# A change to a kernel

A Trainium2 kernel in Tile. Each change is traced through the code before it is run; then its result is given, and at the end why.

## The kernel

This version passes the check below. Lines that stand in the diff are not repeated here, as marked.

~~~python
from contextlib import ExitStack
import concourse.bass as bass
import concourse.tile as tile
from concourse import mybir
from concourse.masks import make_identity
from concourse._compat import with_exitstack
F32 = mybir.dt.float32
FR = mybir.dt.float32r
AF = mybir.ActivationFunctionType
ALU = mybir.AluOpType
ET = mybir.EngineType
AX = mybir.AxisListType
PSUM = bass.MemoryType.PSUM
X_A11, X_A12, X_A22, X_S1, X_S2, X_S3, X_S4 = range(7)
W_B11, W_B22, W_B21, W_T1, W_T2, W_T3, W_T4 = range(7)
PROD = {
    1: (X_A11, W_B11),
    2: (X_A12, W_B21),
    3: (X_S4, W_B22),
    4: (X_A22, W_T4),
    5: (X_S1, W_T1),
    6: (X_S2, W_T2),
    7: (X_S3, W_T3),
}
@with_exitstack
def kernel_body(
    ctx: ExitStack,
    tc: tile.TileContext,
    x: bass.AP,
    cx: bass.AP,
    Wq: bass.AP,
    bq: bass.AP,
    Wk: bass.AP,
    bk: bass.AP,
    Wv: bass.AP,
    bv: bass.AP,
    w_router: bass.AP,
    w_gating: bass.AP,
    w_gate: bass.AP,
    w_up: bass.AP,
    w_down: bass.AP,
    out: bass.AP,
):
    nc = tc.nc
    P = 128
    B, TQ, D = x.shape
    TK = cx.shape[1]
    E, _, FF = w_gate.shape
    KC = D // P
    NJ = FF // (2 * P)
    NT = B * TQ
    KT = 125
    NK = TK // KT
    G = 4
    GT = G * TQ
    NH = 2
    HT = NT // NH
    HB = B // NH
    N = HT // 2
    NTT = HT // P
    SCALE = 1.0 / 16.0
    EPS = 1e-5
# ... lines 63 to 78 stand in the diff
        n = 1
        for s in shape[1:]:
            n *= s
        v = t[: shape[0], :n]
# ... lines 83 to 89 stand in the diff
    make_identity(nc, ident)
    nhalf = cpool.tile([P, G], F32, name="nhalf")
# ... lines 92 to 129 stand in the diff
        nc.scalar.dma_start(wn[:, 0], Wq.rearrange("(c p) d -> p c d", p=P))
        nc.sync.dma_start(wn[:, 1], Wk.rearrange("(c p) d -> p c d", p=P))
        row(b_b[:, 0], bq)
# ... lines 133 to 144 stand in the diff
        for s in range(2):
            for j in range(KC):
                ps = psa([P, D], f"ps_w{s}{j}")
                for i in range(KC):
                    nc.tensor.transpose(
                        ps[:, i * P : (i + 1) * P], wn[:, s, i, j * P : (j + 1) * P], ident
                    )
                nc.scalar.copy(wT[:, s, j, :], ps)
    def join_weights():
        for i in range(KC):
            ps = psa([P, D], f"ps_m{i}")
            for j in range(KC):
                nc.tensor.matmul(
                    ps, wT[:, 0, j, i * P : (i + 1) * P], wT[:, 1, j, :],
                    start=(j == 0), stop=(j == KC - 1),
# ... lines 160 to 166 stand in the diff
                op0=ALU.mult, op1=ALU.add, accum_out=r_sb[:, i : i + 1],
            )
        nc.vector.tensor_tensor_reduce(
            out=junk, in0=b_b[:, 1], in1=b_b[:, 0], scale=1.0, scalar=0.0,
            op0=ALU.mult, op1=ALU.add, accum_out=bqk_b,
        )
    def join_key_bias():
        ps = psa([P, D], "ps_vb")
        for j in range(KC):
            nc.tensor.matmul(
                ps, bkb[:, j, :], wT[:, 0, j, :], start=(j == 0), stop=(j == KC - 1)
            )
        nc.vector.tensor_copy(v_b, ps)
    qkT = {}
    cs = {}
    def attn_group(g):
        xt = xg[g]
        st = spool.tile([TQ, G, nc.vector.BN_STATS_DIM], F32, tag="st4", name=f"sta{g}", bufs=2)
        mv = spool.tile([TQ, G, nc.vector.BN_AGGR_DIM], F32, tag="mv4", name=f"mva{g}", bufs=2)
# ... lines 186 to 219 stand in the diff
                    ps, m_sb[:, k, m * P : (m + 1) * P], xnT[:, k, :],
                    start=(k == 0), stop=(k == KC - 1),
                )
# ... lines 223 to 286 stand in the diff
                nc.tensor.matmul(
# ... lines 288 to 306 stand in the diff
        t0 = b * TQ
        while t0 < (b + 1) * TQ:
            tt, p0 = divmod(t0, P)
            n = min(P - p0, (b + 1) * TQ - t0)
            nc.sync.dma_start(acc[tt][p0 : p0 + n, :], x1[t0 - b * TQ : t0 - b * TQ + n, :])
            t0 += n
        st = spool.tile([TQ, nc.vector.BN_STATS_DIM], F32, tag="st1", name=f"stb{b}")
        mv = spool.tile([TQ, nc.vector.BN_AGGR_DIM], F32, tag="mv1", name=f"mvb{b}")
        nc.vector.bn_stats(st, x1)
        nc.vector.bn_aggr(mv, st)
# ... lines 317 to 375 stand in the diff
        nc.vector.reduce_sum(ps_, pr, axis=AX.X)
        nc.vector.tensor_scalar_add(ps_, ps_, 1e-9)
        nc.vector.reciprocal(ps_, ps_)
# ... lines 379 to 445 stand in the diff
        opening = t // 2 not in bk_
        if opening:
            gather(t // 2)
            bk_[t // 2] = psum(f"D{t // 2}", f"pd{h}_{e}_{t // 2}")
# ... lines 450 to 456 stand in the diff
            done.setdefault(t // 2, []).append((h, e, t, pd))
    def gather(bank, aside=False):
        if len(done.get(bank, ())) < min(2, NTT - 2 * bank):
            return
        for h, e, t, pd in done.pop(bank):
# ... lines 462 to 468 stand in the diff
                nc.vector.scalar_tensor_tensor(
                    acc[tt], pd, w, acc[tt], op0=ALU.mult, op1=ALU.add
                )
        if e == E - 1:
            t0 = (h * NTT + 2 * bank) * P
            a = accs[h, bank]
            nc.sync.dma_start(
# ... lines 476 to 485 stand in the diff
    def unwritten(d):
        n, _, _, fi, t = d[:5]
        halves = ((0,), (0, 1), (1,))[(t > 2) + (t > 3)]
        return n == newest[0] and any(f"hlo{T}{1 - fi}" in carry for T in halves)
    newest = [None]
    owed = [0]
    def fill(k, old_only=False):
        owed[0] += k
        while owed[0] and len(downs) > KEEP and not unwritten(downs[0]) and not (
            old_only and downs[0][0] == newest[0]
        ):
            down_group()
            owed[0] -= 1
# ... lines 499 to 508 stand in the diff
    def finish(*names):
        for name in names:
            if name in carry:
                carry.pop(name)()
    def parts(hid, blk):
        T, F = blk
        return [t[:, T * N : (T + 1) * N] for t in hid[F]]
    def keep_hidden(hid, blk):
        hi, lo = parts(hid, blk)
        s = sg[blk]
        nc.scalar.copy(hi, s)
        carry["hlo%d%d" % blk] = lambda: nc.vector.tensor_sub(lo, s, f(hi))
    def put_off(hid, blk, src):
        s = sg[blk]
        hi, lo = parts(hid, blk)
        carry["hf%d%d" % blk] = lambda: nc.vector.tensor_mul(s, s, src)
# ... lines 525 to 628 stand in the diff
        else:
            carry["silu01"] = lambda: silu(n, (0, 1), c12)
        if up:
            T_OF = (range(0, 3), range(4, NTT), range(3, 4))
            order = [(0, t) for t in T_OF[0]]
            order += [(1, t) for t in T_OF[1]]
            order += [(0, t) for t in T_OF[1]] + [(0, 3)]
            order += [(1, t) for t in T_OF[0]] + [(1, 3)]
            if n == len(steps) - 1:
                order.append(order.pop(order.index((0, NTT - 1))))
            seen = set()
# ... lines 640 to 679 stand in the diff
    nc.vector.tensor_copy(bkb, bk_c.unsqueeze(2).to_broadcast([P, KC, P]))
    join_biases()
    turn_weights()
    join_weights()
    go(groups[0], 2)
    batch(0, 2)
    go(groups[0], 2)
    join_key_bias()
    nc.scalar.copy(wv_hi, wv)
    nc.gpsimd.tensor_sub(wv_lo, wv, f(wv_hi))
    batch(1, 2)
    go(groups[0], 2)
    groups[1] = attn_group(1)
    go(groups[1], 3)
    batch(2, 2)
    batch(0)
# ... lines 696 to 805 stand in the diff
    "L0_ffn_w_down",
]
_OUTS = [((16, 112, 256), "float32")]
def kernel(**inputs):
    import numpy as _np
    import concourse.bacc as _bacc
    import concourse.tile as _tile
    from concourse import mybir as _mybir
    from concourse.bass_utils import run_bass_kernel_spmd as _run
    nc = _bacc.Bacc("TRN2", target_bir_lowering=False, num_devices=1)
    arrays, args = {}, []
    for name in _INS:
        a = _np.ascontiguousarray(inputs[name])
        arrays[f"in_{name}_dram"] = a
        args.append(
            nc.dram_tensor(
                f"in_{name}_dram", a.shape, _mybir.dt.from_np(a.dtype), kind="ExternalInput"
            ).ap()
        )
    for i, (shape, dtype) in enumerate(_OUTS):
        dt = _mybir.dt.from_np(_np.dtype(dtype))
        args.append(nc.dram_tensor(f"out_{i}_dram", shape, dt, kind="ExternalOutput").ap())
    with _tile.TileContext(nc) as tc:
        kernel_body(tc, *args)
    r = _run(nc, [arrays], core_ids=[0])
    got = tuple(r.results[0][f"out_{i}_dram"] for i in range(len(_OUTS)))
    return got[0]
~~~

## The check

Each version is built for the chip and then run in the instruction-level simulator with its race detector on. The run must end, and the outputs must be finite and agree with the reference within bounds. A version can fail by a data race, a semaphore race, a deadlock, NaN or inf, wrong values, a read of memory that it has not written, or a refusal by the build. The simulator fills memory that was never written with NaN and refuses most reads of bytes that still belong to an earlier tile. Tile gives a tile its slot at its first write; tiles of one tag take their slots in the order in which the code first writes them, while other ready work may be reordered; a deadlock over slots is found when the kernel is built.

## Change 1, to the kernel above

~~~diff
--- before.py
+++ after.py
@@ -63,16 +63,16 @@
     out_f = out.rearrange("b t d -> (b t) d")
     cpool = ctx.enter_context(tc.tile_pool(name="const", bufs=1))
     fpool = ctx.enter_context(tc.tile_pool(name="ffn", bufs=2))
-    apool = ctx.enter_context(tc.tile_pool(name="attn", bufs=2))
     spool = ctx.enter_context(tc.tile_pool(name="small", bufs=3))
     pspool = ctx.enter_context(tc.tile_pool(name="ps", bufs=1, space=PSUM))
+    ctx.enter_context(tc.manual_schedule(engines={ET.PE, ET.DVE, ET.Activation, ET.Pool}))
+    V, GP = nc.vector, nc.gpsimd
     PASSES = ((0, 0), (0, 1), (1, 0))
     def f(t):
         return t.bitcast(F32)
     def psum(tag, name):
         return pspool.tile([P, 512], F32, tag=tag, name=name)
-    TAGS_ALL = ["a", "A", "B", "C", "D0", "D1", "D2", "D3"]
-    tags = {"list": TAGS_ALL, "n": 0}
+    tags = {"list": ["A", "B", "C", "E", "D0", "D1", "D2", "D3"], "n": 0}
     def psa(shape, name):
         t = psum(tags["list"][tags["n"] % len(tags["list"])], name)
         tags["n"] += 1
@@ -83,7 +83,10 @@
         if len(shape) == 3:
             v = v.rearrange("p (a b) -> p a b", a=shape[1])
         return v
-    zero = fpool.tile([P, 256], F32, tag="y", name="zero", bufs=3)
+    BUFS = {"w": 8, "d": 4, "hhi": 4, "hlo": 4, "s": 11, "v1": 2, "raw": 3, "rawd": 2, "tt": 2, "y": 3}
+    def buf(tag, shape, name, dtype=F32):
+        return fpool.tile(shape, dtype, tag=tag, name=name, bufs=BUFS[tag])
+    zero = buf("y", [P, 256], "zero")
     nc.vector.memset(zero, 0.0)
     zero = zero.bitcast(mybir.dt.bfloat16)
     ident = cpool.tile([P, P], F32, name="ident")
@@ -92,38 +95,51 @@
     nc.vector.memset(nhalf, -0.5)
     warm = cpool.tile([P, G], F32, name="warm")
     nc.scalar.activation(warm, nhalf, AF.Exp)
-    xs_hi = [cpool.tile([P, N], FR, name=f"xs_hi{i}") for i in range(7)]
-    xs_lo = [cpool.tile([P, N], FR, name=f"xs_lo{i}") for i in range(7)]
-    x1T = cpool.tile([P, KC, HT], F32, name="x1T")
+    xs_hi = [[cpool.tile([P, N], FR, name=f"xs_hi{h}{i}") for i in range(7)] for h in range(NH)]
+    xs_lo = [[cpool.tile([P, N], FR, name=f"xs_lo{h}{i}") for i in range(7)] for h in range(NH)]
     pairs = [(h, b, min(2, NTT - 2 * b)) for h in range(NH) for b in range((NTT + 1) // 2)]
     accs = {(h, b): cpool.tile([P, n, D], F32, name=f"acc{h}{b}") for h, b, n in pairs}
     acc = [accs[h, b][:, i, :] for h, b, n in pairs for i in range(n)]
     cw = cpool.tile([P, NT // P, E], F32, name="cw")
-    wv_hi = cpool.tile([P, KC, D], FR, name="wv_hi")
-    wv_lo = cpool.tile([P, KC, D], FR, name="wv_lo")
-    m_sb = cpool.tile([P, KC, D], F32, name="m_sb")
     r_sb = cpool.tile([P, KC], F32, name="r_sb")
-    bv_b = cpool.tile([P, D], F32, name="bv_b")
-    v_b = cpool.tile([P, D], F32, name="v_b")
     bqk_b = cpool.tile([P, 1], F32, name="bqk_b")
     wr = cpool.tile([P, KC, 2 * E], F32, name="wr")
+    WF = 2 * 7 * P
+    wide = [buf("w", [P, WF], f"wide{i}") for i in range(7)]
+    qk_b = [wide[0][:, i * KC * GT : (i + 1) * KC * GT] for i in range(2)]
+    xnT_b = wide[1][:, : KC * GT]
+    x1_b = [wide[1][:TQ, KC * GT + i * D : KC * GT + (i + 1) * D] for i in range(3)]
+    xg_b = [wide[2 + i][:TQ, : G * D] for i in range(3)]
+    ctx_b = [wide[2 + i][:KT, G * D : G * D + NK * D] for i in range(3)]
+    x1T = [wide[5 + h].rearrange("p (k t) -> p k t", k=KC) for h in range(NH)]
+    wn = buf("d", [P, 2, KC, D], "wn")
+    wT = buf("d", [P, 2, KC, D], "wT")
+    wv_b = buf("d", [P, 2, KC, D], "wv_b", FR)
+    wv_hi, wv_lo = wv_b[:, 0], wv_b[:, 1]
+    mix = buf("d", [P, 4, D], "mix")
+    m_sb, bv_b, v_b = mix[:, :KC], mix[:, KC], mix[:, KC + 1]
+    b_b = buf("rawd", [P, 2, D], "b_b")
+    wv = buf("rawd", [P, KC, D], "wv")
+    bk_c = spool.tile([P, KC], F32, tag="bk_c", name="bk_c", bufs=1)
+    junk = cpool.tile([P, D], F32, name="junk")
+    bkb = buf("y", [P, D], "bkb").rearrange("p (k q) -> p k q", k=KC)
     xg = {}
     ctxs = {}
     def load_x(g):
-        t = apool.tile([TQ, G, D], F32, tag="xg", name=f"xg{g}", bufs=3)
+        t = xg_b[g % 3].rearrange("t (b d) -> t b d", b=G)
         nc.sync.dma_start(t, x[g * G : (g + 1) * G].rearrange("b t d -> t b d"))
         xg[g] = t
-    def load_ctx(b, pool=apool, tag="ctx", bufs=2):
-        t = pool.tile([KT, NK, D], F32, tag=tag, name=f"ctx{b}", bufs=bufs)
-        nc.sync.dma_start(t, cx[b].rearrange("(c p) d -> p c d", p=KT))
+    CB = 11
+    def load_ctx(b):
+        i = b % CB
+        if i < 8:
+            t = buf(("hhi", "hlo")[i % 2], [KT, NK, D], f"ctx{b}")
+        else:
+            t = ctx_b[i - 8].rearrange("p (c d) -> p c d", c=NK)
+        src = cx[b].rearrange("(p c) d -> p c d", c=NK)
+        nc.sync.dma_start(t[:TQ], src[:TQ])
+        nc.sync.dma_start(t[TQ:], src[TQ:])
         ctxs[b] = t
-    wn = fpool.tile([P, 2, KC, D], F32, tag="hhi", name="wn", bufs=4)
-    wT = fpool.tile([P, 2, KC, D], F32, tag="hlo", name="wT", bufs=4)
-    bk_c = spool.tile([P, KC], F32, tag="bk_c", name="bk_c", bufs=1)
-    b_b = fpool.tile([P, 2, D], F32, tag="dhi", name="b_b", bufs=2)
-    bkb = fpool.tile([P, D], F32, tag="y", name="bkb", bufs=3)
-    bkb = bkb.rearrange("p (k q) -> p k q", k=KC)
-    wv = fpool.tile([P, KC, D], F32, tag="rawd", name="wv", bufs=2)
     def load_weights():
         def row(t, v):
             nc.sync.dma_start(t, v.rearrange("(o d) -> o d", o=1).to_broadcast([P, D]))
@@ -133,12 +149,12 @@
         with nc.allow_non_contiguous_dma(reason="bias columns"):
             nc.sync.dma_start(bk_c, bk.rearrange("(c p) -> p c", p=P))
         row(b_b[:, 1], bk)
-        ctx_early(0)
-        ctx_early(1)
+        load_ctx(0)
+        load_ctx(1)
         row(bv_b, bv)
-        ctx_early(2)
+        load_ctx(2)
         nc.sync.dma_start(wv, Wv.rearrange("(c p) d -> p c d", p=P))
-        ctx_early(3)
+        load_ctx(3)
         nc.sync.dma_start(wr[:, :, :E], w_router.rearrange("(c p) e -> p c e", p=P))
         nc.sync.dma_start(wr[:, :, E:], w_gating.rearrange("(c p) e -> p c e", p=P))
     def turn_weights():
@@ -160,7 +176,6 @@
                 )
             nc.scalar.copy(m_sb[:, i, :], ps)
     def join_biases():
-        junk = apool.tile([P, D], F32, tag="junk", name="junkb", bufs=1)
         for i in range(KC):
             nc.vector.tensor_tensor_reduce(
                 out=junk, in0=wn[:, 1, i, :], in1=b_b[:, 0], scale=1.0, scalar=0.0,
@@ -186,34 +201,34 @@
         rs = spool.tile([TQ, G], F32, tag="rs4", name=f"rsa{g}", bufs=2)
         for i in range(G):
             if i % 2 == 0:
-                yield "rest", 1
+                yield
             nc.vector.bn_stats(st[:, i, :], xt[:, i, :])
             nc.vector.bn_aggr(mv[:, i, :], st[:, i, :])
         nc.vector.tensor_scalar_add(rs, mv[:, :, 1], EPS)
         nc.gpsimd.tensor_tensor(rs, rs, nhalf[:TQ, :G], op=ALU.pow)
-        xn = apool.tile([TQ, G, D], F32, tag="xn", name=f"xn{g}", bufs=1)
+        xn2 = [buf("tt", [TQ, 2, D], f"xn{g}_{i}") for i in range(2)]
+        xn = [xn2[i // 2][:, i % 2, :] for i in range(G)]
         for i in range(G):
             if i % 2 == 0:
-                yield "rest", 1
+                yield
             nc.vector.tensor_scalar(
-                xn[:, i, :], xt[:, i, :], mv[:, i, 0:1], rs[:, i : i + 1],
+                xn[i], xt[:, i, :], mv[:, i, 0:1], rs[:, i : i + 1],
                 op0=ALU.subtract, op1=ALU.mult,
             )
             nc.gpsimd.tensor_add(xt[:, i, :], xt[:, i, :], bv_b[:TQ])
-        xnT = apool.tile([P, KC, GT], F32, tag="xnT", name=f"xnT{g}", bufs=1)
+        xnT = xnT_b.rearrange("p (k t) -> p k t", k=KC)
         c = spool.tile([TQ, G], F32, tag="c", name=f"c{g}", bufs=2)
-        junk = apool.tile([TQ, D], F32, tag="junk", name=f"junk{g}", bufs=1)
         for k in range(KC):
-            yield "end", None
+            yield
             ps = psa([P, GT], f"ps_xT{g}_{k}")
             for i in range(G):
                 nc.tensor.transpose(
-                    ps[:, i * TQ : (i + 1) * TQ], xn[:, i, k * P : (k + 1) * P], ident[:TQ, :TQ]
+                    ps[:, i * TQ : (i + 1) * TQ], xn[i][:, k * P : (k + 1) * P], ident[:TQ, :TQ]
                 )
             nc.scalar.copy(xnT[:, k, :], ps)
-        qk = apool.tile([P, KC, GT], F32, tag="qkT", name=f"qkT{g}")
+        qk = qk_b[g % 2].rearrange("p (k t) -> p k t", k=KC)
         for m in range(KC):
-            yield "end", None
+            yield
             ps = psa([P, GT], f"ps_qk{g}_{m}")
             for k in range(KC):
                 nc.tensor.matmul(
@@ -223,64 +238,50 @@
             nc.scalar.activation(qk[:, m, :], ps, AF.Identity, bias=r_sb[:, m : m + 1])
             for i in range(2 * m, 2 * m + 2):
                 nc.vector.tensor_tensor_reduce(
-                    out=junk, in0=xn[:, i, :], in1=v_b[:TQ], scale=1.0, scalar=0.0,
+                    out=junk[:TQ], in0=xn[i], in1=v_b[:TQ], scale=1.0, scalar=0.0,
                     op0=ALU.mult, op1=ALU.add, accum_out=c[:, i : i + 1],
                 )
         nc.vector.tensor_scalar(c, c, bqk_b[:TQ], None, op0=ALU.add)
         cs[g] = c
         qkT[g] = qk
-    def attn_batch(b, spread):
+    def attn_batch(b):
         g, i = divmod(b, G)
         ct = ctxs[b]
-        if spread:
-            t = apool.tile([P, KC, TK], F32, tag="ctT", name=f"ctT{b}", bufs=1)
-            ctT = [t[:, k, :] for k in range(KC)]
-        else:
-            ctT = [tmp("s", f"ctT{b}_{k}", 11)[:, :TK] for k in range(KC)]
+        ctT = [buf("s", [P, TK], f"ctT{b}_{k}") for k in range(KC)]
         for k in range(KC):
-            yield (("end", 1), ("mid", 0))[k]
             ps = psa([P, TK], f"ps_cT{b}_{k}")
             for c in range(NK):
                 nc.tensor.transpose(
                     ps[:, c * KT : (c + 1) * KT], ct[:, c, k * P : (k + 1) * P], ident[:KT, :KT]
                 )
             nc.scalar.copy(ctT[k], ps)
-        yield "end", 0
-        while g not in qkT:
-            yield "end", 0
+            yield
         sc = psa([TQ, TK], f"ps_s{b}")
         for k in range(KC):
             nc.tensor.matmul(
                 sc, qkT[g][:, k, i * TQ : (i + 1) * TQ], ctT[k],
                 start=(k == 0), stop=(k == KC - 1),
             )
-        if spread:
-            yield "head", 1
         mx = spool.tile([TQ, 1], F32, tag="mx", name=f"mx{b}")
         nc.vector.reduce_max(mx, sc, axis=AX.X)
         cb = cs[g][:, i : i + 1]
         nc.vector.tensor_scalar(mx, mx, cb, None, op0=ALU.add)
         nb = spool.tile([TQ, 1], F32, tag="nb", name=f"nb{b}")
         nc.vector.tensor_scalar(nb, cb, mx, SCALE, op0=ALU.subtract, op1=ALU.mult)
-        yield "act", 1
-        p = apool.tile([TQ, TK], F32, tag="p", name=f"p{b}")
+        yield
+        p = buf("s", [TQ, TK], f"p{b}")
         l = spool.tile([TQ, 1], F32, tag="l", name=f"l{b}")
         nc.scalar.activation(p, sc, AF.Exp, bias=nb, scale=SCALE, accum_out=l)
-        if spread:
-            nc.scalar.activation(warm, nhalf, AF.Silu)
-        yield "end", 1
-        pT = apool.tile([KT, NK, TQ], F32, tag="pT", name=f"pT{b}")
+        yield
+        pT = buf("s", [KT, NK, TQ], f"pT{b}")
         ps = psa([KT, NK, TQ], f"ps_pT{b}")
         for c in range(NK):
             nc.tensor.transpose(ps[:, c, :], p[:, c * KT : (c + 1) * KT], ident[:TQ, :TQ])
-        if spread:
-            yield "act", 0
         nc.scalar.copy(pT, ps)
         rl = spool.tile([TQ, 1], F32, tag="rl", name=f"rl{b}")
         nc.vector.reciprocal(rl, l)
-        yield "mid", 0
-        aT_hi = apool.tile([P, KC, TQ], FR, tag="aT_hi", name=f"aTh{b}", bufs=1)
-        aT_lo = apool.tile([P, KC, TQ], FR, tag="aT_lo", name=f"aTl{b}", bufs=1)
+        yield
+        aT = buf("v1", [P, 2, KC, TQ], f"aT{b}", FR)
         ps = psa([P, KC, TQ], f"ps_aT{b}")
         for k in range(KC):
             for c in range(NK):
@@ -288,19 +289,17 @@
                     ps[:, k, :], ct[:, c, k * P : (k + 1) * P], pT[:, c, :],
                     start=(c == 0), stop=(c == NK - 1),
                 )
-        nc.scalar.copy(aT_hi, ps)
-        nc.vector.tensor_sub(aT_lo, ps, f(aT_hi))
-        yield "end", 1
+        nc.scalar.copy(aT[:, 0], ps)
+        nc.vector.tensor_sub(aT[:, 1], ps, f(aT[:, 0]))
+        yield
         po = psa([TQ, D], f"ps_o{b}")
         for k in range(KC):
             for s, (a, w) in enumerate(PASSES):
                 nc.tensor.matmul(
-                    po, (aT_hi, aT_lo)[a][:, k, :], (wv_hi, wv_lo)[w][:, k, :],
+                    po, aT[:, a, k, :], (wv_hi, wv_lo)[w][:, k, :],
                     start=(k == 0 and s == 0), stop=(k == KC - 1 and s == 2),
                 )
-        if spread or b >= HB:
-            yield "rest", 0
-        x1 = apool.tile([TQ, D], F32, tag="x1", name=f"x1_{b}", bufs=2)
+        x1 = x1_b[b % 3]
         nc.vector.scalar_tensor_tensor(
             x1, po, rl, xg[g][:, i, :], op0=ALU.mult, op1=ALU.add
         )
@@ -317,59 +316,63 @@
         rs = spool.tile([TQ, 1], F32, tag="rs1", name=f"rsb{b}")
         nc.vector.tensor_scalar_add(rs, mv[:, 1:2], EPS)
         nc.gpsimd.tensor_tensor(rs, rs, nhalf[:TQ, :1], op=ALU.pow)
-        yield "tail", 0
-        x1n = apool.tile([TQ, D], F32, tag="x1n", name=f"x1n{b}", bufs=2)
+        yield
+        x1n = buf("y", [TQ, D], f"x1n{b}")
         nc.vector.tensor_scalar(x1n, x1, mv[:, 0:1], rs, op0=ALU.subtract, op1=ALU.mult)
-        yield "mid", 1
+        yield
         ps = psa([P, KC, TQ], f"ps_x1T{b}")
         for k in range(KC):
             nc.tensor.transpose(ps[:, k, :], x1n[:, k * P : (k + 1) * P], ident[:TQ, :TQ])
-        cols = slice((b % HB) * TQ, (b % HB + 1) * TQ)
-        nc.scalar.copy(x1T[:, :, cols], ps)
-    def blocks_of_x(c0, c1):
-        return [x1T[:, k, s * N + c0 : s * N + c1] for s in range(2) for k in range(KC)]
-    def split_x(i, src, c0, c1, eng):
-        nc.scalar.copy(xs_hi[i][:, c0:c1], src)
-        eng.tensor_sub(xs_lo[i][:, c0:c1], src, f(xs_hi[i][:, c0:c1]))
-    def logits(ps, *tiles):
-        for j in tiles:
+        h, at = divmod(b, HB)
+        nc.scalar.copy(x1T[h][:, :, at * TQ : (at + 1) * TQ], ps)
+        yield
+    def blocks_of_x(h, c0, c1):
+        return [x1T[h][:, k, s * N + c0 : s * N + c1] for s in range(2) for k in range(KC)]
+    def split_x(h, i, src, c0, c1, eng):
+        nc.scalar.copy(xs_hi[h][i][:, c0:c1], src)
+        eng.tensor_sub(xs_lo[h][i][:, c0:c1], src, f(xs_hi[h][i][:, c0:c1]))
+    def sums(b, eng):
+        h = b // HB
+        c0 = (b % HB - HB // 2) * TQ
+        c1 = c0 + TQ
+        a11, a12, a21, a22 = blocks_of_x(h, c0, c1)
+        t = buf("s", [P, 4, TQ], f"sx{b}")
+        s1, s2, s3, s4 = (t[:, i, :] for i in range(4))
+        nc.vector.tensor_add(s1, a21, a22)
+        nc.vector.tensor_sub(s2, s1, a11)
+        split_x(h, X_S2, s2, c0, c1, eng)
+        nc.vector.tensor_sub(s3, a11, a21)
+        split_x(h, X_S1, s1, c0, c1, eng)
+        nc.vector.tensor_sub(s4, a12, s2)
+        split_x(h, X_S3, s3, c0, c1, eng)
+        split_x(h, X_A22, a22, c0, c1, eng)
+        split_x(h, X_S4, s4, c0, c1, eng)
+    def route(h):
+        ps = psa([P, NTT, 2 * E], f"ps_lg{h}")
+        for j in range(NTT):
             for k in range(KC):
                 nc.tensor.matmul(
-                    ps[:, j, :], x1T[:, k, j * P : (j + 1) * P], wr[:, k, :],
+                    ps[:, j, :], x1T[h][:, k, j * P : (j + 1) * P], wr[:, k, :],
                     start=(k == 0), stop=(k == KC - 1),
                 )
-    def route(h):
-        if h == 0:
-            ps = psum("D3", "ps_lg0")[:, : NTT * 2 * E].rearrange("p (j s) -> p j s", j=NTT)
-            logits(ps, *range(0, 2))
-            yield
-            logits(ps, *range(2, 3))
-            yield "act", 0
-            logits(ps, *range(3, 5))
-            yield "end", 0
-            logits(ps, *range(5, NTT))
-        else:
-            yield "mid", 1
-            ps = psa([P, NTT, 2 * E], "ps_lg1")
-            logits(ps, *range(0, 4))
-            yield "end", 1
-            logits(ps, *range(4, NTT))
+            if j == 3:
+                yield
         lg = spool.tile([P, NTT, 2, E], F32, tag="lg", name=f"lg{h}", bufs=1)
         nc.scalar.copy(lg, ps.rearrange("p j (s e) -> p j s e", s=2))
-        yield "rest", 1
         mx = spool.tile([P, NTT, 2], F32, tag="lmx", name=f"lmx{h}", bufs=1)
         nc.vector.reduce_max(mx, lg, axis=AX.X)
         nc.vector.tensor_sub(lg, lg, mx.unsqueeze(3).to_broadcast([P, NTT, 2, E]))
-        yield "act", 1
+        yield
         nc.scalar.activation(lg[:, :, 0, :], lg[:, :, 0, :], AF.Exp)
         nc.scalar.activation(lg[:, :, 1, :], lg[:, :, 1, :], AF.Exp, scale=10.0)
-        nc.scalar.activation(warm, nhalf, AF.Silu)
-        yield "rest", 1
+        if h == NH - 1:
+            nc.scalar.activation(warm, nhalf, AF.Silu)
+        yield
         sm = spool.tile([P, NTT, 2], F32, tag="lsm", name=f"lsm{h}", bufs=1)
         nc.vector.reduce_sum(sm, lg, axis=AX.X)
         nc.vector.reciprocal(sm, sm)
         nc.vector.tensor_mul(lg, lg, sm.unsqueeze(3).to_broadcast([P, NTT, 2, E]))
-        yield "rest", 1
+        yield
         pr = spool.tile([P, NTT, E], F32, tag="lpr", name=f"lpr{h}", bufs=1)
         nc.vector.tensor_mul(pr, lg[:, :, 0, :], lg[:, :, 1, :])
         ps_ = spool.tile([P, NTT], F32, tag="lps", name=f"lps{h}", bufs=1)
@@ -379,67 +382,84 @@
         nc.vector.tensor_mul(
             cw[:, h * NTT : (h + 1) * NTT, :], pr, ps_.unsqueeze(2).to_broadcast([P, NTT, E])
         )
-    steps = [(h, e, j, m) for h in range(NH) for e in range(E) for j in range(NJ) for m in range(2)]
+        yield
+    steps = [(e, h, j, m) for e in range(E) for h in range(NH) for j in range(NJ) for m in range(2)]
+    PER = 2 * NJ
+    NW = E * PER
     wts = {}
     wds = {}
     raws = {}
-    def load_raw(n):
-        if n >= len(steps) or n in raws:
-            return
-        h, e, j, m = steps[n]
-        src = (w_gate, w_up)[m]
+    rawds = {}
+    tts = {}
+    def load_raw(k):
+        e, i = divmod(k, PER)
+        j, m = divmod(i, 2)
         fs = slice(2 * j * P, (2 * j + 2) * P)
-        raw = fpool.tile([P, 4, P], F32, tag="raw", name=f"raw{n}", bufs=4)
+        raw = buf("raw", [P, 4, P], f"raw{k}")
         nc.sync.dma_start(
             raw.rearrange("p (k s) f -> p k (s f)", k=KC),
-            src[e, :, fs].rearrange("(k p) f -> p k f", p=P),
+            (w_gate, w_up)[m][e, :, fs].rearrange("(k p) f -> p k f", p=P),
         )
-        rd = None
-        if m == 1:
-            rd = fpool.tile([P, 2, D], F32, tag="rawd", name=f"rawd{n}", bufs=2)
-            nc.sync.dma_start(rd, w_down[e, fs, :].rearrange("(s p) d -> p s d", p=P))
-        raws[n] = (raw, rd)
-    def load_t(n):
-        if n >= len(steps):
-            return
-        load_raw(n)
-        raw = raws[n][0]
-        b12, b11, b22, b21 = (raw[:, i, :] for i in range(4))
-        tt = fpool.tile([P, 4, P], F32, tag="tt", name=f"tt{n}", bufs=2)
+        raws[k] = raw
+    def load_rawd(q):
+        e, j = divmod(q, NJ)
+        fs = slice(2 * j * P, (2 * j + 2) * P)
+        rawds[q] = buf("rawd", [P, 2, D], f"rawd{q}")
+        nc.sync.dma_start(rawds[q], w_down[e, fs, :].rearrange("(s p) d -> p s d", p=P))
+    def load_t(k):
+        b12, b11, b22, b21 = (raws[k][:, i, :] for i in range(4))
+        tt = buf("tt", [P, 4, P], f"tt{k}")
         t1, t2, t3, t4 = (tt[:, i, :] for i in range(4))
         nc.gpsimd.tensor_sub(t1, b12, b11)
         nc.gpsimd.tensor_sub(t3, b22, b12)
         nc.gpsimd.tensor_sub(t2, b22, t1)
         nc.gpsimd.tensor_sub(t4, b21, t2)
-        hi = fpool.tile([P, 7, P], FR, tag="whi", name=f"whi{n}", bufs=3)
-        lo = fpool.tile([P, 7, P], FR, tag="wlo", name=f"wlo{n}", bufs=3)
-        wts[n] = (hi, lo)
-        tts[n] = tt
-    def wparts(n):
-        return ((slice(0, 3), raws[n][0][:, 1:4]), (slice(3, 7), tts[n]))
-    def load_hi(n, part):
-        if n < len(steps):
-            d, w = wparts(n)[part]
-            nc.scalar.copy(wts[n][0][:, d], w)
-    def load_lo(n):
-        if n < len(steps) and n not in ready:
-            ready.add(n)
-            for d, w in wparts(n):
-                nc.gpsimd.tensor_sub(wts[n][1][:, d], w, f(wts[n][0][:, d]))
-    ready = set()
-    tts = {}
-    def load_d(n):
-        rd = raws[n][1]
-        dhi = fpool.tile([P, 2, D], FR, tag="dhi", name=f"dhi{n}", bufs=2)
-        dlo = fpool.tile([P, 2, D], FR, tag="dlo", name=f"dlo{n}", bufs=2)
-        nc.scalar.copy(dhi, rd)
-        nc.gpsimd.tensor_sub(dlo, rd, f(dhi))
-        wds[n] = (dhi, dlo)
+        tts[k] = tt
+    def wparts(k):
+        return ((slice(0, 3), raws[k][:, 1:4]), (slice(3, 7), tts[k]))
+    def load_hi(k, part):
+        if k not in wts:
+            t = buf("w", [P, 2, 7, P], f"w{k}", FR)
+            wts[k] = (t[:, 0], t[:, 1])
+        d, w = wparts(k)[part]
+        nc.scalar.copy(wts[k][0][:, d], w)
+    def load_lo(k):
+        for d, w in wparts(k):
+            nc.gpsimd.tensor_sub(wts[k][1][:, d], w, f(wts[k][0][:, d]))
+    def load_d(q):
+        t = buf("d", [P, 2, 2, D], f"wd{q}", FR)
+        nc.scalar.copy(t[:, 0], rawds[q])
+        nc.gpsimd.tensor_sub(t[:, 1], rawds[q], f(t[:, 0]))
+        wds[q] = (t[:, 0], t[:, 1])
+    todo = {}
+    def plan(n, what, k):
+        todo.setdefault((n, what), []).append(k)
+    for k in range(NW):
+        e, i = divmod(k, PER)
+        if e == 0:
+            n = i - 2
+            plan(n - 1, "raw", k)
+        else:
+            n = 2 * PER * (e - 1) + PER + (2, 4, 6, 7, 8, 10, 12, 13)[i]
+            plan(n - 2, "raw", k)
+        plan(n if e == 0 else n - 1, "t", k)
+        plan(n, "hi", k)
+        plan(n + 1, "lo", k)
+    for q in range(E * NJ):
+        e, j = divmod(q, NJ)
+        n = 2 * j + 1 if e == 0 else 2 * PER * (e - 1) + PER + 2 * j + 7
+        plan(n - 3, "rawd", q)
+        plan(n, "d", q)
+    def due(n, what, *more):
+        for k in todo.pop((n, what), ()):
+            {"raw": load_raw, "rawd": load_rawd, "t": load_t, "lo": load_lo, "d": load_d,
+             "hi": load_hi}[what](k, *more)
     downs = []
     banks = {}
     done = {}
     def down_group():
-        n, h, e, fi, t, hs, first, last = downs.pop(0)
+        n, h, q, fi, t, hs, first, last = downs.pop(0)
+        e = q // NJ
         if (h, e) not in banks:
             banks[(h, e)] = {}
         bk_ = banks[(h, e)]
@@ -450,7 +470,7 @@
         pd = bk_[t // 2][:, (t % 2) * D : (t % 2 + 1) * D]
         for s, (a, w) in enumerate(PASSES):
             nc.tensor.matmul(
-                pd, hs[a][:, t * P : (t + 1) * P], wds[n][w][:, fi, :],
+                pd, hs[a][:, t * P : (t + 1) * P], wds[q][w][:, fi, :],
                 start=(opening and s == 0), stop=(last and s == 2), skip_group_check=True,
             )
         if last:
@@ -462,7 +482,7 @@
             tt = h * NTT + t
             w = cw[:, tt, e : e + 1]
             if aside:
-                y = fpool.tile([P, D], F32, tag="y", name=f"y{h}_{e}_{t}", bufs=3)
+                y = buf("y", [P, D], f"y{h}_{e}_{t}")
                 nc.scalar.activation(y, pd, AF.Copy, scale=w)
                 nc.gpsimd.tensor_add(acc[tt], acc[tt], y)
             else:
@@ -476,10 +496,12 @@
                 out_f[t0 : t0 + a.shape[1] * P, :].rearrange("(t p) d -> p t d", p=P), a
             )
     def prod(n, ps, i, start, stop):
+        e, h, j, m = steps[n]
+        w_ = wts[e * PER + 2 * j + m]
         xi, wi = PROD[i]
         for s, (w, a) in enumerate(PASSES):
             nc.tensor.matmul(
-                ps, wts[n][w][:, wi, :], (xs_hi, xs_lo)[a][xi],
+                ps, w_[w][:, wi, :], (xs_hi, xs_lo)[a][h][xi],
                 start=(start and s == 0), stop=(stop and s == 2), skip_group_check=True,
             )
     KEEP = 6
@@ -499,10 +521,10 @@
         if len(downs) <= KEEP:
             owed[0] = 0
     sg = {}
-    def tmp(tag, n, bufs=1):
-        return fpool.tile([P, N], F32, tag=tag, name=f"{tag}_{n}", bufs=bufs)
+    def tmp(tag, n):
+        return buf(tag, [P, N], f"{tag}_{n}")
     def silu(n, blk, src):
-        s = tmp("s", f"{n}s", 11) if blk == (0, 0) else src
+        s = tmp("s", f"{n}s") if blk == (0, 0) else src
         nc.scalar.activation(s, src, AF.Silu)
         sg[blk] = s
     carry = {}
@@ -525,104 +547,92 @@
         carry["hhi%d%d" % blk] = lambda: nc.scalar.copy(hi, s)
         carry["hlo%d%d" % blk] = lambda: nc.vector.tensor_sub(lo, s, f(hi))
     waiting = []
-    def offer(place, kind):
-        for it in waiting:
-            if it[1][0] == place and it[1][1] in (kind, None):
-                it[1] = next(it[0], None)
-                if it[1] is None:
-                    waiting.remove(it)
-                return
-    def background(gen):
-        waiting.append([gen, next(gen)])
-    def step(n, new_x=None):
-        h, e, j, m = steps[n]
+    def offer(n=1):
+        while n and waiting:
+            try:
+                next(waiting[0])
+                n -= 1
+            except StopIteration:
+                waiting.pop(0)
+    def step(n):
+        e, h, j, m = steps[n]
         up = m == 1
-        load_raw(n + 3)
-        load_t(n + 2)
-        load_lo(n + 1)
+        for what in ("raw", "rawd", "t", "lo"):
+            due(n, what)
+        hi_now = list(todo.get((n, "hi"), ()))
+        todo.pop((n, "hi"), None)
+        def hi(part):
+            for k in hi_now:
+                load_hi(k, part)
         if up:
             hid = [
                 (
-                    fpool.tile([P, HT], FR, tag="hhi", name=f"hhi{n}_{F}", bufs=4),
-                    fpool.tile([P, HT], FR, tag="hlo", name=f"hlo{n}_{F}", bufs=4),
+                    buf("hhi", [P, HT], f"hhi{n}_{F}", FR),
+                    buf("hlo", [P, HT], f"hlo{n}_{F}", FR),
                 )
                 for F in range(2)
             ]
-        def renew(*blocks):
-            if new_x:
-                for k in blocks:
-                    new_x(k)
-        pa, pb, pc = (psum(t, f"p{t}{n}")[:, :N] for t in "ABC")
-        finish("hf10", "hf01", "lo_S3")
+        pa, pb, pc, pe = (psum(t, f"p{t}{n}")[:, :N] for t in "ABCE")
+        finish("hf10", "hf01")
         if up:
             finish("hlo11")
             gather(1)
-        offer("head", m)
+        offer()
         prod(n, pa, 1, True, False)
-        v1 = tmp("v1", n, 2)
+        v1 = tmp("v1", n)
         nc.scalar.copy(v1, pa)
         finish("silu01", "hhi10", "hhi01")
-        offer("act", m)
-        renew("A11")
-        prod(n, pb, 6, True, False)
-        w16 = tmp("s", f"{n}w", 11)
+        offer()
+        prod(n, pb, 6, True, True)
+        w16 = tmp("s", f"{n}w")
         nc.vector.tensor_add(w16, v1, pb)
         if up:
             finish("hlo10")
             newest[0] = n
-            finish("lo_A11")
         else:
             finish("hlo00", "hlo01")
             gather(2, True)
-        load_hi(n + 2, 0)
-        renew("S2")
+        hi(0)
         prod(n, pc, 5, True, False)
         fill(1, not up)
         prod(n, pa, 2, False, True)
         if up:
             nc.vector.tensor_mul(sg[(0, 0)], sg[(0, 0)], pa)
-            load_hi(n + 2, 1)
-            load_d(n)
-            renew("S1")
+            hi(1)
+            due(n, "d")
         else:
             silu(n, (0, 0), pa)
             gather(3, True)
-            load_hi(n + 2, 1)
-        prod(n, pb, 7, False, False)
-        u3 = tmp("s", f"{n}u", 11)
-        nc.vector.tensor_add(u3, v1, pb)
-        c22 = u3
+            hi(1)
+        prod(n, pe, 7, True, True)
+        u3 = tmp("s", f"{n}u")
+        nc.vector.tensor_add(u3, w16, pe)
+        c22 = tmp("s", f"{n}c22")
         nc.vector.tensor_add(c22, u3, pc)
-        crowded = any(it[1] == ("rest", 0) for it in waiting)
-        offer("rest", m)
+        offer()
         fill(2)
-        offer("mid", m)
+        offer()
         fill(1)
         if up:
             keep_hidden(hid, (0, 0))
-            renew("A12")
         else:
-            gather(0, crowded)
+            gather(0)
             silu(n, (1, 1), c22)
-        prod(n, pb, 4, False, True)
-        c21 = tmp("s", f"{n}c", 11)
-        nc.vector.tensor_add(c21, v1, pb)
+        prod(n, pb, 4, True, True)
+        c21 = u3
+        nc.vector.tensor_add(c21, u3, pb)
         if up:
             nc.vector.tensor_mul(sg[(1, 1)], sg[(1, 1)], c22)
             keep_hidden(hid, (1, 1))
-            finish("lo_S1")
-            offer("tail", m)
-            renew("S3", "A22")
         else:
             silu(n, (1, 0), c21)
-            offer("tail", m)
+        offer()
         fill(2)
         prod(n, pc, 3, False, True)
         c12 = w16
         nc.vector.tensor_add(c12, w16, pc)
         fill(1)
-        offer("end", m)
-        renew("S4")
+        offer()
         if up:
             for blk, src in (((1, 0), c21), ((0, 1), c12)):
                 put_off(hid, blk, src)
@@ -640,40 +650,44 @@
             for F, t in order:
                 last = j == NJ - 1 and t in seen
                 seen.add(t)
-                downs.append((n, h, e, 1 - F, t, hid[F], j == 0, last))
-    ctx.enter_context(tc.manual_schedule(engines={ET.PE, ET.DVE, ET.Activation, ET.Pool}))
-    V, GP = nc.vector, nc.gpsimd
+                downs.append((n, h, e * NJ + j, 1 - F, t, hid[F], j == 0, last))
     WARM = 8
-    idle = psum("a", "idle")
+    idle = psum("A", "idle")
     def go(gen, n=1):
         for _ in range(n):
             next(gen, None)
-    def ctx_early(b):
-        load_ctx(b, fpool, ("hhi", "hlo")[b % 2], 4)
-    FIRST = HB + 2
-    start = [max(0, 2 * b - 2) for b in range(FIRST)]
+    start = [max(0, 2 * b - 2) for b in range(B)]
+    LAST = start[B - 1] + 8
     load_x(0)
     load_weights()
     load_x(1)
-    ctx_early(4)
+    load_ctx(4)
     load_x(2)
+    for b in range(5, CB):
+        load_ctx(b)
     groups = {0: attn_group(0)}
     batches = {}
-    at = [0] * FIRST
+    at = [0] * B
     def batch(b, n=1):
         if at[b] == 0:
-            batches[b] = attn_batch(b, False)
-            next(batches[b])
+            batches[b] = attn_batch(b)
         go(batches[b], n)
         at[b] += n
     def tick(t, order=(3, 4, 2, 5, 6, 0, 1, 8, 7)):
         for s in order:
-            for b in range(FIRST):
-                if t - start[b] == s == at[b] and not (b >= HB and s == 8):
+            for b in range(B):
+                if t - start[b] == s == at[b]:
                     batch(b)
-        for b in range(5, FIRST):
-            if t == start[b] - 4:
-                ctx_early(b)
+        for b in range(CB, B):
+            if t == start[b - CB] + 6:
+                load_ctx(b)
+        for b in range(B):
+            if b % HB >= HB // 2 and t == start[b] + 8:
+                sums(b, GP)
+            if b % HB == HB // 2 - 1 and t == start[b] + 9:
+                h = b // HB
+                for i in range(2):
+                    split_x(h, (X_A11, X_A12)[i], blocks_of_x(h, 0, N)[i], 0, N, GP)
     for _ in range(WARM):
         nc.tensor.matmul(idle, zero[:, :P], zero, start=True, stop=True)
     go(groups[0], 3)
@@ -696,110 +710,62 @@
     batch(1)
     batch(3, 2)
     batch(2)
-    a_sum = []
-    for tag in ("whi", "wlo"):
-        t = fpool.tile([P, 2, N], F32, tag=tag, name=f"sx{tag}", bufs=3)
-        a_sum += [t[:, 0, :], t[:, 1, :]]
-    def sums(b, eng):
-        c0 = (b - HB // 2) * TQ
-        c1 = c0 + TQ
-        a11, a12, a21, a22 = blocks_of_x(c0, c1)
-        s1, s2, s3, s4 = (t[:, c0:c1] for t in a_sum)
-        nc.vector.tensor_add(s1, a21, a22)
-        nc.vector.tensor_sub(s2, s1, a11)
-        split_x(X_S2, s2, c0, c1, eng)
-        nc.vector.tensor_sub(s3, a11, a21)
-        split_x(X_S1, s1, c0, c1, eng)
-        nc.vector.tensor_sub(s4, a12, s2)
-        split_x(X_S3, s3, c0, c1, eng)
-        split_x(X_A22, a22, c0, c1, eng)
-        split_x(X_S4, s4, c0, c1, eng)
-    last = start[HB - 1] + 8
-    tags["list"] = [t for t in TAGS_ALL if t != "D3"]
-    router = route(0)
-    for t in range(3, last - 1):
-        if t == last - 2:
-            go(router)
-        tick(t, (6, 4, 2, 0, 8) if t == last - 2 else (3, 4, 2, 5, 6, 0, 1, 8, 7))
+    T_STEP = LAST - 4
+    routers = [route(h) for h in range(NH)]
+    for t in range(3, T_STEP):
+        tick(t)
         go(groups[1], {3: 2, 5: 1, 6: 1, 7: 2}.get(t, 0))
-        if t == 8:
-            groups[2] = attn_group(2)
-        if 8 <= t <= 15:
-            go(groups[2], 2 if t == 8 else 1)
-        if t in (6, 8):
-            load_t(t // 2 - 3)
-        if t in (9, 11):
-            load_hi(t // 2 - 4, 0)
-            load_hi(t // 2 - 4, 1)
-        if t == 10:
-            load_lo(0)
+        for g in (2, 3):
+            if t == 8 * g - 8:
+                groups[g] = attn_group(g)
+            if 8 * g - 8 <= t <= 8 * g - 1:
+                go(groups[g], 2 if t == 8 * g - 8 else 1)
         if t == 11:
             load_x(3)
-        if t in (12, 14):
-            i = t // 2 - 6
-            split_x((X_A11, X_A12)[i], blocks_of_x(0, N)[i], 0, N, GP)
-        if t in (last - 5, last - 3):
-            sums(HB - 4 + (t - last + 5) // 2, GP)
-    tick(last - 1, (3,))
-    sums(HB - 2, GP)
-    tick(last - 1, (7,))
-    tick(last - 1, (5, 4, 6))
-    go(router)
-    tick(last, (8,))
-    sums(HB - 1, V)
-    tick(last)
-    tags["list"] = ["D2"]
-    def second_half():
-        yield "mid", 0
-        yield from batches[HB + 1]
-        for b in range(FIRST, B):
-            if b + 1 < B:
-                load_ctx(b + 1)
-            yield from attn_batch(b, True)
-        yield from route(1)
-        yield from sums_later()
-    def sums_later():
-        a11, a12, a21, a22 = blocks_of_x(0, N)
-        for i in range(2):
-            t = apool.tile([P, KC, GT], F32, tag="qkT", name=f"sx{i}b")
-            a_sum[2 * i], a_sum[2 * i + 1] = t[:, 0, :], t[:, 1, :]
-        s1, s2, s3, s4 = a_sum
-        for o, u, v, op in (
-            (s1, a21, a22, ALU.add), (s2, s1, a11, ALU.subtract),
-            (s3, a11, a21, ALU.subtract), (s4, a12, s2, ALU.subtract),
-        ):
-            if o is not s2 and o is not s4:
-                yield "rest", 1
-            nc.gpsimd.tensor_tensor(o, u, v, op=op)
-    def new_x(name):
-        a11, a12, a21, a22 = blocks_of_x(0, N)
-        s1, s2, s3, s4 = a_sum
-        i, src = {
-            "A11": (X_A11, a11), "A12": (X_A12, a12), "A22": (X_A22, a22), "S1": (X_S1, s1),
-            "S2": (X_S2, s2), "S3": (X_S3, s3), "S4": (X_S4, s4),
-        }[name]
-        nc.scalar.copy(xs_hi[i], src)
-        if name in ("A11", "S1", "S3"):
-            carry["lo_" + name] = lambda: V.tensor_sub(xs_lo[i], src, f(xs_hi[i]))
-        else:
-            GP.tensor_sub(xs_lo[i], src, f(xs_hi[i]))
-    load_ctx(FIRST)
-    per_half = len(steps) // NH
+        if start[HB - 1] + 9 <= t:
+            go(routers[0])
+        if t == 12:
+            due(-3, "raw")
+            due(-2, "raw")
+            due(-2, "rawd")
+        if t in (25, 27):
+            due((t - 25) // 2 - 2, "t")
+        if t == 28:
+            due(-1, "raw")
+        if t == 29:
+            for part in range(2):
+                load_hi(0, part)
+            todo.pop((-2, "hi"))
+        if t == 31:
+            due(-1, "lo")
+    def rest():
+        for t in range(T_STEP, LAST + 1):
+            for s in (3, 4, 2, 5, 6, 0, 1, 8, 7):
+                for b in range(B):
+                    if t - start[b] == s == at[b]:
+                        batch(b)
+                        yield
+            for b in (B - 2, B - 1):
+                if t == start[b] + 8:
+                    sums(b, GP)
+                    yield
+        yield from routers[1]
+    tags["list"] = ["D0", "D1", "D2", "D3"]
+    waiting.append(rest())
+    for part in range(2):
+        load_hi(1, part)
+    todo.pop((-1, "hi"))
     for n in range(len(steps)):
-        if n == 0:
-            waiting += [[router, ("act", 0)], [batches[HB], ("rest", 0)]]
-            background(second_half())
-            background(attn_group(3))
+        step(n)
         if n == 1:
-            tags["list"] = ["a"]
-        assert not (waiting and n == per_half - 1)
-        step(n, new_x if n == per_half - 1 else None)
+            offer(99)
     KEEP = 0
     finish("hlo00", "hf10", "hlo11", "hhi10", "hf01", "hhi01", "hlo10", "hlo01")
     while downs:
         down_group()
         for bank in range(4):
             gather(bank)
+    assert not todo, todo
 _INS = [
     "x", "ctx_1024", "L0_xattn_Wq", "L0_xattn_bq", "L0_xattn_Wk", "L0_xattn_bk", "L0_xattn_Wv",
     "L0_xattn_bv", "L0_ffn_w_router", "L0_ffn_w_gating", "L0_ffn_w_gate", "L0_ffn_w_up",
~~~

### Trace

1. The diff, in order.
- Pools and tags: `apool` goes and manual scheduling moves to the top. PSUM tag "a" becomes "E". `BUFS`/`buf` set the slot counts.
- Constants: `xs_hi`/`xs_lo` double per half. `wide` adds seven [P,1792] tiles in tag "w". `wn`, `wT`, `wv_b` and `mix` share tag "d".
- Loads: `load_x` and `load_ctx` use views of `wide`. ctx rows become "(p c)".
- `attn_group` and `attn_batch`: plain yields; temporaries move to tags tt, s, v1, y.
- `route`, `split_x` and `blocks_of_x` take a half h; `sums` derives it from b.
- Steps run e, then h, with `plan`/`due` driving the weight loads.
- `step`: bank E is added, `new_x` is dropped.
- Driver: `tick` covers all B batches, `rest()` carries the tail, and the final assert checks `todo`.

2. Sizes. B=16 and TQ=112 give NT=1792, HT=896, HB=8, N=448, NTT=7, GT=448, KC=2. The offset tuple has eight entries, so PER=8 and NJ=4. In `wide`, qk uses 2·896=1792 floats, xnT plus x1 uses 896+768=1664, and x1T uses 2·896=1792. Each fits. TK and NK are not fixed by a printed line; `ctT` of [P,TK] inside tag s is small either way. Reordering keys to "(p c)" permutes keys identically in scores and values, so softmax is unaffected.

3. Does SBUF still fit? fpool bytes per partition: w 57344, d 16384, hhi and hlo 28672, s 19712, v1 3584, raw 6144, rawd 4096, tt 4096, y 3072, total 143104. cpool: xs 28·1792=50176, acc 14336, ident 512, junk 1024. The sum is 209152. Small tiles add about 1.4 KB plus roughly 156 bytes per expert. The Trainium skill gives about 208 KiB usable, 212992 bytes, leaving room for about 15 experts. E is not printed, so this is not a finding.

4. Does tag "w" deadlock? Eight slots: seven wides and w0 at t=29. w1 follows t=31. wide3 holds xg1 (last read batch 7) and ctx9 (read at stage 5 of batch 9, t=21), so it is free. w2 can use wide4, whose last reader is batch 11 stage 6 at t=26. w3 can use wide5 after `routers[0]`. Later w8 is written at step 10, and w0 is last read at step 8; k=15 is written at 21, and w7 is last read at 15. No cycle appears.

5. Other tags. raw: at step 13, k=11 takes the slot of k=8, whose lo ran at step 11. d: wd4 at step 15 replaces wd0, used by the downs of step 9; 14 downs are added per pair of steps and 14 are filled. s: gate steps create s, w16, u3, c22 and up steps three, the same counts as before, since c21 now reuses u3. PSUM: A, B, C, E, D0 to D3 are eight tags. `prod(n, pb, 6, True, True)` closes bank B and E takes product 7 separately; the u3 sum w16+pe equals v1 plus products 6 and 7.

6. Weight schedule before step 0. Raw −3, −2, −1, rawd −2, t −2, −1 and lo −1 are run by the tick loop; hi −2 and −1 are loaded and popped by hand. For k=1, lo falls at step 0 and is run by `due(n, what)`. These entries all close.

7. Who writes `xs_hi[1]` and `xs_lo[1]`? A11 and A12 come from `split_x` in `tick` when `t == start[b] + 9` with b=11: start is 20, so t=29, inside the loop. The other five operands are written only by `sums(b, eng)`, 112 columns per call, at `c0 = (b % HB - HB // 2) * TQ`. Four calls are needed for h=1: b=12, 13, 14, 15.

8. Running the loop for those calls. `start[b] = max(0, 2 * b - 2)`, so start[15]=28, `LAST = start[B - 1] + 8` = 36 and `T_STEP = LAST - 4` = 32. The loop `for t in range(3, T_STEP)` ends at t=31. In `tick`, `t == start[b] + 8` gives:
- b=12: 22+8=30, called.
- b=13: 24+8=32, not reached.
- b=14: 34, not reached; b=15: 36, not reached.
`rest()` starts at t=32, but its call is `for b in (B - 2, B - 1): if t == start[b] + 8`, which covers only b=14 (t=34) and b=15 (t=36).

9. Is b=13 caught elsewhere? Its attention stage 8 does run in `rest()` at t=32, since `range(B)` is used there: it has nine yields, stages 0 to 8, and stage 8 writes x1T[1]. That fills the source only. `routers[1]` writes cw. `sums_later`, which formed the sums for the second half, and `new_x`, which wrote its split operands, are removed. No printed line calls `sums(13, ...)`, and the one assert, `assert not todo, todo`, concerns weights.

10. Consequence. With b=13, c0=(5−4)·112=112. Columns 112 to 223 of X_S1, X_S2, X_S3, X_S4 and X_A22 in `xs_hi[1]` and `xs_lo[1]` are never written. These tiles sit in cpool with bufs=1 and their own slots, so no earlier tile supplies data. Steps 0 to 7 use h=0. Step 8 is (e=0, h=1, j=0, m=0): `prod(n, pa, 1, True, False)` reads A11, which is complete, then `prod(n, pb, 6, True, True)` reads `(xs_hi, xs_lo)[a][h][xi]` with xi=X_S2 over all 448 columns. That matmul reads the unwritten 112 columns.

11. Check of half 0 for contrast: b=4 to 7 have start+8 at 14, 16, 18 and 20, all inside the loop, so h=0 is complete. The fault is limited to batch 13.

12. Remaining places: `load_x(3)` at t=11 overwrites xg0 after batch 3 stage 6 at t=10. ctx11 to ctx15 load at `start[b - CB] + 6`, after stage 5 has read the old tile. Neither fails.

13. Weighing: the missing `sums(13)` is certain on every schedule, since no instruction writes those columns. The forecast is that the run stops, or is flagged, at the first matmul of product 6 in step 8 for reading never-written SBUF; the NaN it would spread is a consequence. Space and slots are lesser doubts.

Verdict before the run: it reads memory that it has not written, or goes out of bounds (chance of passing: 4 in 100).

### Result

The version deadlocked.

~~~text
DeadlockException: Deadlock detected!
Tile rawd6_2828 (needed by I-2829, InstDMACopy from kernel.py::408) is waiting for a slot of tag 'rawd' of pool 'ffn' (bufs=2); all of that tag's slots are held by rawd4_2521, rawd5_2670.
Tile raw13_2826 (needed by I-2827, InstDMACopy from kernel.py::399) is waiting for a slot of tag 'raw' of pool 'ffn' (bufs=3); all of that tag's slots are held by raw10_2519, raw11_2592, raw12_2668.
Tile tt12_2746 (needed by I-2747, InstTensorTensor from kernel.py::413) is waiting for a slot of tag 'tt' of pool 'ffn' (bufs=2); all of that tag's slots are held by tt10_2594, tt11_2672.
If the tiles on a line above must be live at the same time, raise bufs= for their tag or give some of them another tag.
  line 794, in kernel: with _tile.TileContext(nc) as tc:
~~~

## Trying a fix

The lines name tt12, raw13 and rawd6; tt12 is the root. With PER=8, k=10, 11 and 12 have n=14, 15 and 16, so step 15 runs `load_t(12)` and `load_lo(10)`. The change's tuple ("raw", "rawd", "t", "lo") puts the former first. Both write on the Pool engine, which the manual schedule keeps in code order. tt12 needs tt10's slot, but tt10's last reader, `load_lo(10)`, stands behind it. Steps stop there: raw10 is never released for raw13 (step 16), nor rawd4, copied in step 15, for rawd6. Running "lo" first frees tt10 without a third slot. No other pair in the table collides so. Separately, trace steps 8 to 10 hold: `sums(13)`, due at t=32, is never called, so `rest()` must cover B - 3 too.

~~~diff
--- before.py
+++ after.py
@@ -558,5 +558,5 @@
         e, h, j, m = steps[n]
         up = m == 1
-        for what in ("raw", "rawd", "t", "lo"):
+        for what in ("raw", "rawd", "lo", "t"):
             due(n, what)
         hi_now = list(todo.get((n, "hi"), ()))
@@ -746,5 +746,5 @@
                         batch(b)
                         yield
-            for b in (B - 2, B - 1):
+            for b in (B - 3, B - 2, B - 1):
                 if t == start[b] + 8:
                     sums(b, GP)
~~~

`load_lo(10)` needs only the hi halves of step 14, so it can run, and tt10, raw10 and then rawd4 become free. `sums(13)` fills columns 112 to 223 after batch 13's stage 8, adding one short-lived tile in tag s and one yield, both finished by `offer(99)` after step 1. SBUF does not grow. The remaining risk is a fault in later steps or a race that the deadlock hid; a pass is likely. Chance of passing: 85 in 100.

The patched version passed the check.

The run confirms that the two edits together pass in the simulator; no chip ran it. Neither hunk was run alone, so `sums(13)` rests on the trace's reading. The forecast's "needs only the hi halves of step 14" is too narrow: `load_lo(10)` also reads raw10 and tt10, filled in steps 12 and 13. The swap cures the deadlock; each step's `load_t` now queues behind its `load_lo`, and nothing else of the change is given up.

## Why change 1 failed

The rule that decides the case is that a fixed stream cannot wait on its own later instruction. It comes from the code, where `manual_schedule` names `ET.Pool`, and from the message. Before the change, step n wrote t of n+2, which needs the slot of tile n, whose lo had run in step n-1. That fixed offset kept the reader a step ahead.

On a chip. The build stops while the instructions are being ordered, so no program exists and nothing reaches a chip.

The trace in hindsight. Step 5 went wrong by omission: under "Other tags" it tested raw, d and s but never tt, which has two slots. It sampled raw at step 13 and stopped. Step 4's "No cycle appears" speaks of tag w alone, and holds there.

Listing t against lo of the tile two earlier shows the gap: t11 at 14 after lo9 at 13, t12 at 15 with lo10 at 15, t13 at 17 after lo11 at 16.

Steps 7 to 10 hold on the missing `sums(13)`, and the patched version adds `B - 3`. That failure was never seen in a run, because the build stopped first. Step 13 ranked it first without clearing the slot tags.

To carry over. When a change replaces a fixed load offset by a table of step numbers on manually ordered engines, list, for each small tag whose tiles are released in the order of their first writes, the step of every write and of the last read of the tile `bufs` earlier. Where no other slot of the tag can be free at the write, the read must not, in one engine's fixed order, stand behind the write, nor wait for anything that does, whether in a later step or in the same one.
